# A change to a kernel

A Trainium2 kernel in raw Bass. Each change is traced through the code before it is run; then its result is given, and at the end why.

## The inputs

From the reference program:

~~~python
kernel_name = 'mk_flamingo_gated_d2_seqx_r8_2b9ef7'
~~~

The reference program's inputs, by name, type and shape:

~~~text
x: float32 [2, 512, 128]
ctx_1024: float32 [2, 77, 128]
mask_BxS2_bk0: bool [2, 77]
g_xattn: float32 [2]
g_ffn: float32 [2]
L0_xattn_Wq: float32 [128, 128]
L0_xattn_Wk: float32 [64, 128]
L0_xattn_Wv: float32 [128, 128]
L0_xattn_Wo: float32 [128, 128]
L0_xattn_lambda_q1: float32 [64]
L0_xattn_lambda_k1: float32 [64]
L0_xattn_lambda_q2: float32 [64]
L0_xattn_lambda_k2: float32 [64]
L0_ffn_Wr: float32 [128, 8]
L0_ffn_br: float32 [8]
L0_ffn_W1: float32 [8, 128, 512]
L0_ffn_b1: float32 [8, 512]
L0_ffn_W2: float32 [8, 512, 128]
L0_ffn_b2: float32 [8, 128]
L1_xattn_Wq: float32 [128, 1024]
L1_xattn_Wkv: float32 [128, 2048]
L1_xattn_Wo: float32 [1024, 128]
L1_xattn_bo: float32 [128]
L1_ffn_clip_x: float32 [1]
L1_ffn_clip_down: float32 [1]
L1_ffn_w_gate: float32 [352, 128]
L1_ffn_w_up: float32 [352, 128]
L1_ffn_w_down: float32 [128, 352]
~~~

## The kernel

This version passes the check below. Parts that the changes do not touch are left out, as marked.

~~~python
import math
from contextlib import ExitStack
import concourse.bass as bass
from concourse import mybir
F32 = mybir.dt.float32
F32R = mybir.dt.float32r
BF16 = mybir.dt.bfloat16
U8 = mybir.dt.uint8
ALU = mybir.AluOpType
ACT = mybir.ActivationFunctionType
AX = mybir.AxisListType.X
P = 128
B, N, D = 2, 512, 128
S = 77
T = B * N
NTILE = T // P
HD = D // 2
E, F = 8, 512
FT = F // P
H1, DH = 16, 64
INNER = H1 * DH
NI = INNER // P
HS = H1 * S
NB = -(-HS // P)
I = 352
IT = 3
ILAST = I - 2 * P
LAMBDA_INIT = 0.8 - 0.6 * math.exp(-0.3 * 12)
EPS = 1e-5
TOP_P = 0.8
QMAX = 127.0
MAGIC = 1.5 * 2.0 ** 23
NEG = -3.4028234663852886e38
CH_T0 = [0, 2, 5]
CH_NT = [2, 3, 3]
CAUSAL = S - N + 1
assert (N // P - 1) * P - 1 + CAUSAL <= 0, "rows before the last tile see no context token"
HG = [(0, 6), (6, 6), (12, 4)]
G3 = [(0, 3), (3, 3), (6, 2)]
EARLY = dict(ctxT=B * S, wkT2=2 * HD, wvT=D, woT=D, wq=D)
LATE = dict(b1T=E * FT, b2T=E, wr=E, gsc=6, br=E, bo=D, lam=4 * HD)
def ranges(widths):
    at, found = 0, {}
    for name, w in widths.items():
        found[name] = (at, at + w)
        at += w
    return found, at
def build(nc, x, early, late, mask, l1w_in, ffnw_in, experts, out):
    st = ExitStack()
    with st:
        def sb(name, shape, dt=F32):
            return st.enter_context(nc.sbuf_tensor(name, shape, dt))
        def sem(name):
            return st.enter_context(nc.semaphore(name))
        ps = st.enter_context(nc.psum_tensor("ps", [P, 8, 512], F32))
        gates_dram = nc.dram_tensor("gates_dram", (E, T), F32).ap()
        ident = sb("ident", [P, P])
# ... lines 58 to 63 left out
        def of(t, at, name):
            return t[:, at[name][0]:at[name][1]]
# ... lines 66 to 68 left out
        gth = sb("gth", [P, 6])
# ... lines 70 to 85 left out
        VV = sb("VV", [S, B, 2, D])
# ... lines 87 to 104 left out
        G = sb("G", [P, 2, T])
# ... lines 106 to 123 left out
        VOT = sb("VOT", [P, B, H1 * S])
        VO = sb("VO", [P, B, NB, D])
        usum = sb("usum", [P, B])
        urow = sb("urow", [P, B, D])
        tbo = sb("tbo", [P, D])
        SC = sb("SC", [P, B, H1, S])
        PR = sb("PR", [P, B, H1 * S])
        PT = sb("PT", [P, NB, P])
# ... lines 132 to 135 left out
        PTB = [PT, SC[:].rearrange("p b h s -> p (b h s)")[:, 0:NB * P].rearrange("p (j d) -> p j d", d=P)]
# ... lines 137 to 155 left out
        hq = l1w[:, 0:IT * T].rearrange("p (i t) -> p i t", i=IT)
        hmx = sb("hmx", [P, IT * 2])
        hmxr = sb("hmxr", [P, 1])
        hmxa = sb("hmxa", [P, 1])
        sh = sb("sh", [P, 1])
        shi = sb("shi", [P, 1])
        hqb = kv1T[:].rearrange("p a i b -> p (a i b)")[:, 0:IT * T // 2].bitcast(BF16).rearrange(
            "p (i t) -> p i t", i=IT)
        otmp = xT[:].rearrange("p (t d) -> p t d", d=D)
        names = """acc_zero x_loaded0 x_loaded1 x_loaded2 early_loaded late_loaded mask_loaded l1wa_loaded l1wb_loaded
            ffnw_loaded pool_const mask_ready dve_step pool_step
            lam_summed tanh_ready lam_exp tgli_ready kv0_ready kv0_evac a0_ready a0_evac_a a0_evac_d vv_evac
            ve_ready rstd_ready xn_ready xt_ready xt_evac sc0_ready nmx0_ready exp0_ready w_ready wt_ready wt_evac
            pv_ready sq_ready rms_ready x1_ready x2t_ready xhi_ready xlo_ready xt2_evac
            logit_ready lgsub_ready lgexp_ready gate_ready gt_ready gt_evac gt_stored
            prep_ready pevac_a pevac_d usum_ready u_ready urow_ready row_added
            vw_ready vw_evac acct_ready x2_ready vo_ready vo_evac
            wmx_ready wqf_ready wq_ready wq_evac sd_ready sd_evac
            sc1_ready sc1_masked nmx1_ready exp1_ready pr_ready pt_ready pt_evac_a pt_evac_d pv1_ready x3_ready
            xmx_ready xmxa_ready sxi_ready qf_a qf_d qt_ready q_ready gu_ready sl_ready h_ready hmx_ready hmxa_ready
            shi_ready hqf_ready hqf_ready_p hqb_ready dn_ready o_ready out_ready_p out_ready_d out_stored
            raw_loaded0 raw_loaded1 g_loaded0 g_loaded1 whi_ready w1_split w2_split up_done h32_ready hi_ready
            b1_ready lo_dve lo_pool down_done y_mul y_done""".split()
        s = {n: sem(n) for n in names}
        LAG = 2
        POOL_LO = [(0, 1), (1, 1), (3, 1)]
        def on_pool(e, ft, ci):
            return (ft, ci) in POOL_LO and not (fixed(e) and (e, ft) == (E - 1, FT - 1))
        def lo_count(e, ft, ci):
            pool = on_pool(e, ft, ci)
            before = [(f, c) for f in range(FT) for c in range(2) if (f, c) < (ft, ci) and on_pool(e, f, c) == pool]
            each = len(POOL_LO) if pool else 2 * FT - len(POOL_LO)
            return s["lo_pool" if pool else "lo_dve"], each * e + len(before) + 1
        def h_slot(ft, ci):
            return (ft % 2) * 2 + ci
        def y_bank(slot, ci):
            return 4 + slot * 2 + ci
        def earlier(e, ft, back):
            m = ft - back
            return e + m // FT, m % FT, not (isinstance(e, int) and FT * e + m < 0)
        def fixed(e):
            return isinstance(e, int)
        def tok(c):
            return CH_T0[c] * P, CH_NT[c] * P
        PVB = [(3, 0), (4, 1), (5, 2)]
        X2B = [3, 4, 5]
        SCB = [[2, 3, 4], [5, 6, 7]]
        VOU = [(b, j0, nj) for b in range(B) for j0, nj in ((0, 4), (4, 4), (8, 2))]
        VOB = [0, 1]
        GUB = 2
        HQ_DVE, HQ_POOL = 0, 4
        PREP = ([("kT", a, n, 0) for a, n in G3] + [("A", a, n, par) for par in range(2) for a, n in G3]
                + [("vT", a, n, 0) for a, n in G3])
        VWORK = [("VOT", a, n, par) for par in range(2) for a, n in G3]
        def prep_copies(unit, bank, copy):
            kind, n0, cnt, par = unit
            if kind in ("kT", "vT"):
                dst = (kT1 if kind == "kT" else vT1)[:, n0:n0 + cnt, :]
                return copy(dst.rearrange("p i d -> p (i d)"), ps[:, bank, 0:cnt * B * S], 1.0)
            src = ps[:, bank, 0:cnt * B * S].rearrange("p (i b s) -> p i b s", b=B, s=S)
            dst = A1[:] if kind == "A" else VOT[:].rearrange("p b (h s) -> p b h s", s=S)
            dst = dst.rearrange("p b (i two) s -> p i two b s", two=2)[:, n0:n0 + cnt, par, :, :]
            return copy(dst, src, DH ** -0.5 if kind == "A" else 1.0)
        def vo_copies(v, copy):
            b, j0, nj = VOU[v]
            full = min(nj, HS // P - j0)
            last = copy(VO[:, b, j0:j0 + full, :].rearrange("p j d -> p (j d)"), ps[:, VOB[v % 2], 0:full * P], 1.0)
            if full < nj:
                w = HS % P
                last = copy(VO[0:w, b, j0 + full, :], ps[0:w, VOB[v % 2], full * P:(full + 1) * P], 1.0)
            return last
        def pt_copies_a(b, copy):
            dst, w = PTB[b], HS % P
            copy(dst[:, 0:4, :].rearrange("p j d -> p (j d)"), ps[:, 2, :], 1.0)
            copy(dst[:, 8, :], ps[:, 4, 0:P], 1.0)
            return copy(dst[0:w, 9, :], ps[0:w, 4, P:2 * P], 1.0)
        def pt_copies_d(b, copy):
            return copy(PTB[b][:, 4:8, :].rearrange("p j d -> p (j d)"), ps[:, 3, :], 1.0)
        block = st.enter_context(nc.Block())
        @block.sync
        def _(eng):
            xv = x.rearrange("b (t p) d -> p b t d", p=P)
            eng.dma_start(xs[:, 0:2, :], xv[:, :, 3, :]).then_inc(s["x_loaded0"], 16)
            eng.dma_start(early_sb[:], early).then_inc(s["early_loaded"], 16)
            eng.dma_start(xs[:, 2:5, :], xv[:, 0, 0:3, :]).then_inc(s["x_loaded1"], 16)
            eng.dma_start(xs[:, 5:8, :], xv[:, 1, 0:3, :]).then_inc(s["x_loaded2"], 16)
            eng.dma_start(late_sb[:], late).then_inc(s["late_loaded"], 16)
            eng.dma_start(l1w[:, 0:2 * INNER], l1w_in[:, 0:2 * INNER]).then_inc(s["l1wa_loaded"], 16)
            def load_expert(e, slot):
                if not fixed(e) or e >= 2:
                    eng.wait_ge(s["w2_split"], e - 1)
                eng.dma_start(raw[:, slot, :], experts[bass.ds(e, 1), :, :].rearrange("a p f -> p (a f)")).then_inc(
                    s[f"raw_loaded{slot}"], 16)
            def load_gates(e, slot):
                if not fixed(e) or e >= 2:
                    eng.wait_ge(s["y_mul"], 2 * (e - 1))
                eng.dma_start(G[:, slot, :], gates_dram[bass.ds(e, 1), :].broadcast_to([P, T])).then_inc(
                    s[f"g_loaded{slot}"], 16)
            load_expert(0, 0)
            eng.dma_start(l1w[:, 2 * INNER:], l1w_in[:, 2 * INNER:]).then_inc(s["l1wb_loaded"], 16)
            load_expert(1, 1)
            eng.dma_start(mask_u8[:].rearrange("p b s -> p (b s)"), mask).then_inc(s["mask_loaded"], 16)
            eng.dma_start(wf_raw[:], ffnw_in).then_inc(s["ffnw_loaded"], 16)
            load_expert(2, 0)
            load_expert(3, 1)
            eng.wait_ge(s["gt_evac"], 2)
            eng.dma_start(gates_dram, gateT[:]).then_inc(s["gt_stored"], 16)
            eng.wait_ge(s["gt_stored"], 16)
            load_gates(0, 0)
            load_gates(1, 1)
            with eng.Fori(2, E - 3, 2) as e:
                for slot in range(2):
                    load_gates(e + slot, slot)
                    load_expert(e + slot + 2, slot)
            load_gates(E - 2, 0)
            load_gates(E - 1, 1)
            ov = out.rearrange("b (t p) d -> p b t d", p=P)
            eng.wait_ge(s["out_ready_p"], 1)
            eng.dma_start(ov[:, :, 3, :], xs[:, 0:2, :]).then_inc(s["out_stored"], 16)
            eng.dma_start(ov[:, 0, 0:2, :], xs[:, 2:4, :]).then_inc(s["out_stored"], 16)
            eng.wait_ge(s["out_ready_d"], 1)
            eng.dma_start(ov[:, 0, 2, :], xs[:, 4, :]).then_inc(s["out_stored"], 16)
            eng.dma_start(ov[:, 1, 0:3, :], xs[:, 5:8, :]).then_inc(s["out_stored"], 16)
            eng.wait_ge(s["out_stored"], 64)
        @block.gpsimd
        def _(eng):
            steps = [0]
            def step(ins):
                steps[0] += 1
                ins.then_inc(s["pool_step"], 1)
                eng.wait_ge(s["pool_step"], steps[0])
            def inv_root(c, n):
                t0, nt = CH_T0[c], CH_NT[c]
                eng.wait_ge(s["ve_ready"], n)
                eng.tensor_tensor(rstd[:, t0:t0 + nt], ve[:, t0:t0 + nt], mhalf[:, t0:t0 + nt], ALU.pow).then_inc(
                    s["rstd_ready"], 1)
# ... lines 292 to 301 left out
            def split_low(e, slot):
                eng.wait_ge(s["whi_ready"], 2 * e + 1)
                if not fixed(e) or e >= 2:
                    eng.wait_ge(s["up_done"], 2 * FT * (e - 1))
                eng.tensor_tensor(w1lo[:, slot, :], raw[:, slot, 0:F], w1hi[:, slot, :].bitcast(F32),
                                  ALU.subtract).then_inc(s["w1_split"], 1)
                eng.wait_ge(s["whi_ready"], 2 * e + 2)
                if not fixed(e) or e >= 2:
                    eng.wait_ge(s["down_done"], 2 * FT * (e - 1))
                eng.tensor_tensor(w2lo[:, slot, :], raw[:, slot, F:], w2hi[:, slot, :].bitcast(F32),
                                  ALU.subtract).then_inc(s["w2_split"], 1)
            def inv_rms(c):
                t0, nt = CH_T0[c], CH_NT[c]
                eng.wait_ge(s["sq_ready"], c + 1)
                step(eng.tensor_scalar(ms[:, t0:t0 + nt], ss[:, t0:t0 + nt], 1.0 / D, EPS, ALU.mult, ALU.add))
                eng.tensor_tensor(rms[:, t0:t0 + nt], ms[:, t0:t0 + nt], mhalf[:, t0:t0 + nt], ALU.pow).then_inc(
                    s["rms_ready"], 1)
# ... lines 319 to 331 left out
            def expert(e, slot):
                for ft in range(FT):
                    if ft == 2 and (1 <= e < E - 1 if fixed(e) else True):
                        split_low(e + 1, 1 - slot)
                    for ci in range(2):
                        if on_pool(e, ft, ci):
                            hs = h_slot(ft, ci)
                            eng.wait_ge(s["hi_ready"], 2 * (FT * e + ft) + ci + 1)
                            eng.tensor_tensor(hlo[:, hs, :], h32[:, hs, :], hhi[:, hs, :].bitcast(F32),
                                              ALU.subtract).then_inc(s["lo_pool"], 1)
            expert(0, 0)
            expert(1, 1)
            with eng.Fori(2, E - 3, 2) as e:
                for slot in range(2):
                    expert(e + slot, slot)
            expert(E - 2, 0)
            expert(E - 1, 1)
            eng.wait_ge(s["wmx_ready"], 1)
            for c in range(7):
                w = D if c < 6 else I
                last = eng.tensor_scalar(wqf[:, c * D:c * D + w], wf_raw[:, c * D:c * D + w], winv[:, c:c + 1], MAGIC,
                                         ALU.mult, ALU.add)
            last.then_inc(s["wqf_ready"], 1)
            inv_root(0, 7)
            eng.wait_ge(s["x2_ready"], 3)
            for b in range(B):
                t0, nt = CH_T0[1 + b], CH_NT[1 + b]
                eng.wait_ge(s["urow_ready"], b + 1)
                eng.tensor_tensor(xs[:, t0:t0 + nt, :], xs[:, t0:t0 + nt, :],
                                  urow[:, b, :].unsqueeze(1).broadcast_to([P, nt, D]), ALU.add).then_inc(s["row_added"], 1)
            inv_root(1, 8)
            inv_root(2, 9)
            inv_root(0, 10)
            RMAX = bass.bass_isa.ReduceOp.absmax
            eng.wait_ge(s["xmx_ready"], 1)
            eng.partition_all_reduce(xmxa[:], xmx[:], P, RMAX).then_inc(s["xmxa_ready"], 1)
            eng.wait_ge(s["hmx_ready"], 1)
            eng.partition_all_reduce(hmxa[:], hmxr[:], P, RMAX).then_inc(s["hmxa_ready"], 1)
            eng.wait_ge(s["shi_ready"], 1)
            half, it = divmod(HQ_POOL, IT)
            t = slice(half * 512, (half + 1) * 512)
            eng.tensor_scalar(hq[:, it, t], hq[:, it, t], shi[:], MAGIC, ALU.mult, ALU.add).then_inc(s["hqf_ready_p"], 1)
            eng.wait_ge(s["o_ready"], 1)
            eng.tensor_tensor(xs[:, 0:4, :], xs[:, 0:4, :], otmp[:, 0:4, :], ALU.add).then_inc(s["out_ready_p"], 1)
        @block.scalar
        def _(eng):
            eng.wait_ge(s["kv0_ready"], 1)
            eng.activation(kv0T[:].rearrange("p a b -> p (a b)"), ps[:, 7, 0:2 * B * S], ACT.Copy).then_inc(s["kv0_evac"], 1)
            eng.wait_ge(s["late_loaded"], 16)
            eng.activation(gth[:, 0:4], gsc[:, 0:4], ACT.Tanh)
            eng.activation(gth[:, 4:6], gsc[:, 4:6], ACT.Tanh, scale=0.5).then_inc(s["tanh_ready"], 1)
            eng.wait_ge(s["a0_ready"], 1)
            eng.activation(A0[:, :, 0, :], ps[:, 6, 0:B * S].rearrange("p (b s) -> p b s", b=B), ACT.Copy,
                           scale=HD ** -0.5).then_inc(s["a0_evac_a"], 1)
            def xt_evac(c):
                t0, w = tok(c)
                eng.wait_ge(s["xt_ready"], c + 1)
                eng.activation(xT[:, t0:t0 + w], ps[:, c, 0:w], ACT.Copy).then_inc(s["xt_evac"], 1)
            def exps(c):
                eng.wait_ge(s["nmx0_ready"], c + 1)
                for j in range(CH_NT[c]):
                    for h in range(2):
                        i = 2 * (CH_T0[c] + j) + h
                        last = eng.activation(E0[:, CH_T0[c] + j, h, :], ps[:, 3 + c, (2 * j + h) * S:(2 * j + h + 1) * S],
                                              ACT.Exp, bias=nmx0[:, i:i + 1], accum_out=se0[:, i:i + 1])
                last.then_inc(s["exp0_ready"], 1)
            def wt_evac(c):
                t0, nt = CH_T0[c], CH_NT[c]
                eng.wait_ge(s["wt_ready"], c + 1)
                eng.activation(wT[:, t0:t0 + nt, :].rearrange("p t d -> p (t d)"), ps[0:S, c, 0:nt * P],
                               ACT.Copy).then_inc(s["wt_evac"], 1)
            def squares(c):
                eng.wait_ge(s["pv_ready"], c + 1)
                for j in range(CH_NT[c]):
                    t = CH_T0[c] + j
                    last = eng.activation(sq[:, t, :], ps[:, PVB[c][0], j * D:(j + 1) * D], ACT.Square,
                                          accum_out=ss[:, t:t + 1])
                last.then_inc(s["sq_ready"], 1)
            def split_high(e, slot):
                eng.wait_ge(s[f"raw_loaded{slot}"], 8 * (e - slot) + 16)
                if not fixed(e) or e >= 2:
                    eng.wait_ge(s["up_done"], 2 * FT * (e - 1))
                eng.activation(w1hi[:, slot, :], raw[:, slot, 0:F], ACT.Copy).then_inc(s["whi_ready"], 1)
                if not fixed(e) or e >= 2:
                    eng.wait_ge(s["down_done"], 2 * FT * (e - 1))
                eng.activation(w2hi[:, slot, :], raw[:, slot, F:], ACT.Copy).then_inc(s["whi_ready"], 1)
            def copy(dst, src, scale):
                return eng.activation(dst, src, ACT.Copy, scale=scale)
            def prep_evacs(lo, hi):
                for u in range(lo, hi):
                    if u % 2 == 0:
                        eng.wait_ge(s["prep_ready"], u + 1)
                        prep_copies(PREP[u], 6, copy).then_inc(s["pevac_a"], 1)
            for c in range(3):
                xt_evac(c)
            vvp = ps[0:S, 5, :].rearrange("p (b a d) -> p b a d", b=B, a=2)
            eng.activation(VV[:, :, 0, :], vvp[:, :, 0, :], ACT.Copy)
            eng.wait_ge(s["tgli_ready"], 1)
            eng.activation(VV[:, :, 1, :], vvp[:, :, 1, :], ACT.Copy, scale=tgli[0:S, :]).then_inc(s["vv_evac"], 1)
            eng.wait_ge(s["lam_summed"], 1)
            eng.activation(lam_e[:], lam_s[:], ACT.Exp).then_inc(s["lam_exp"], 1)
# ... lines 433 to 447 left out
            for c in range(3):
                t0, w = tok(c)
                eng.wait_ge(s["x2t_ready"], c + 1)
                eng.activation(xhi[:, t0:t0 + w], ps[:, X2B[c], 0:w], ACT.Copy).then_inc(s["xhi_ready"], 1)
            for c in range(3):
                t0, w = tok(c)
                eng.wait_ge(s["xlo_ready"], c + 1)
                eng.activation(xT[:, t0:t0 + w], ps[:, X2B[c], 0:w], ACT.Copy).then_inc(s["xt2_evac"], 1)
            def expert(e, slot):
                eng.wait_ge(s["b1_ready"], e + 1)
                for ft in range(FT):
# ... lines 459 to 471 left out
                    if fixed(e) and (e, ft) == (1, 1):
                        for i in range(2):
                            eng.wait_ge(s["gt_ready"], i + 1)
                            eng.activation(gateT[:, i * 512:(i + 1) * 512], ps[0:E, 6 + i, :], ACT.Copy).then_inc(
                                s["gt_evac"], 1)
                    if ft == 2 and (1 <= e < E - 1 if fixed(e) else True):
# ... lines 478 to 485 left out
            for u, unit in enumerate(VWORK):
                eng.wait_ge(s["vw_ready"], u + 1)
                prep_copies(unit, u % 2, copy).then_inc(s["vw_evac"], 1)
            eng.wait_ge(s["xt_ready"], 4)
            eng.activation(xT[:, 0:2 * P], ps[:, 5, 0:2 * P], ACT.Copy).then_inc(s["xt_evac"], 1)
            eng.wait_ge(s["vw_evac"], len(VWORK))
            for b in range(B):
                eng.activation(PR[:, b, :], VOT[:, b, :], ACT.Copy, scale=1.0 / S, accum_out=usum[:, b:b + 1]).then_inc(
                    s["usum_ready"], 1)
            eng.wait_ge(s["usum_ready"], B)
            for h in range(H1):
                if h in [h0 for h0, nh in HG]:
                    eng.wait_ge(s["nmx1_ready"], [h0 for h0, nh in HG].index(h) + 1)
                last = eng.activation(PR[:, 0, h * S:(h + 1) * S], SC[:, 0, h, :], ACT.Exp, bias=nmx1[:, 0, h:h + 1],
                                      accum_out=se1[:, 0, h:h + 1])
            last.then_inc(s["exp1_ready"], 1)
            def vo_evacs(lo, hi):
                for v in range(lo, hi):
                    eng.wait_ge(s["vo_ready"], v + 1)
                    vo_copies(v, copy).then_inc(s["vo_evac"], 1)
            vo_evacs(0, 2)
            eng.wait_ge(s["nmx1_ready"], len(HG) + 1)
            eng.activation(PR[:, 1, :], SC[:, 1, :, :].rearrange("p h s -> p (h s)"), ACT.Exp).then_inc(s["exp1_ready"], 1)
            vo_evacs(2, 4)
            eng.wait_ge(s["pt_ready"], 1)
            pt_copies_a(0, copy).then_inc(s["pt_evac_a"], 1)
            vo_evacs(4, 6)
            eng.wait_ge(s["pt_ready"], 2)
            pt_copies_a(1, copy).then_inc(s["pt_evac_a"], 1)
            eng.wait_ge(s["wq_ready"], 1)
            for n in range(2):
                eng.activation(wguT[:, n, :, :].rearrange("p t d -> p (t d)"), ps[:, 6 + n, 0:IT * P], ACT.Copy, bias=-MAGIC)
            eng.activation(wdT[:, 0:2, :].rearrange("p t d -> p (t d)"), ps[:, 5, 0:2 * P], ACT.Copy, bias=-MAGIC)
            eng.activation(wdT[0:ILAST, 2, :], ps[0:ILAST, 5, 2 * P:3 * P], ACT.Copy, bias=-MAGIC).then_inc(s["wq_evac"], 1)
            eng.wait_ge(s["sd_ready"], 1)
            eng.activation(sdg[:], ps[:, 5, 3 * P:4 * P], ACT.Copy, scale=gth[:, 3:4]).then_inc(s["sd_evac"], 1)
            eng.wait_ge(s["sxi_ready"], 1)
            eng.activation(xn[:, 4:8, :], xn[:, 4:8, :], ACT.Copy, scale=sxi[:], bias=MAGIC).then_inc(s["qf_a"], 1)
            for u in range(2 * IT):
                half, it = divmod(u, IT)
# ... lines 526 to 529 left out
                eng.activation(sl[0:rows, u % 2, :], ps[0:rows, 2 * (u % 3) + GUB, :], ACT.Silu,
                               scale=gsx[0:rows, it:it + 1]).then_inc(s["sl_ready"], 1)
            eng.wait_ge(s["shi_ready"], 1)
            for u in range(2 * IT):
                if u not in (HQ_DVE, HQ_POOL):
                    half, it = divmod(u, IT)
                    rows = P if it < 2 else ILAST
                    hv = hq[0:rows, it, half * 512:(half + 1) * 512]
                    eng.activation(hv, hv, ACT.Copy, scale=shi[0:rows, :], bias=MAGIC).then_inc(s["hqf_ready"], 1)
        @block.tensor
        def _(eng):
            def tr(dst, src, n=P):
                return eng.transpose(dst, src, ident[0:n, 0:n])
            def mm(dst, lhsT, rhs, start=True, stop=True):
                return eng.matmul(dst, lhsT, rhs, start=start, stop=stop)
            eng.wait_ge(s["early_loaded"], 16)
            mm(ps[:, 7, 0:B * S], wkT2, ctxT)
            mm(ps[:, 7, B * S:2 * B * S], wvT, ctxT).then_inc(s["kv0_ready"], 1)
            for b in range(B):
                mm(ps[0:S, 5, b * 256:b * 256 + P], ctxT[:, b * S:(b + 1) * S], wvT)
# ... lines 550 to 556 left out
            def transposes(c, bank, n):
                eng.wait_ge(s["xn_ready"], n)
                for j in range(CH_NT[c]):
                    last = tr(ps[:, bank, j * P:(j + 1) * P], xn[:, CH_T0[c] + j, :])
                return last
            def batch(c, j):
                return j if c == 0 else c - 1
            def scores(c):
                eng.wait_ge(s["xt_evac"], c + 1)
                for j in range(CH_NT[c]):
                    t = CH_T0[c] + j
                    last = mm(ps[:, 3 + c, j * 2 * S:(j + 1) * 2 * S], xT[:, t * P:(t + 1) * P],
                              A0[:, batch(c, j), :, :].rearrange("p h s -> p (h s)"))
                last.then_inc(s["sc0_ready"], 1)
            def attend(c):
                eng.wait_ge(s["w_ready"], c + 1)
                for j in range(CH_NT[c]):
                    last = tr(ps[0:S, c, j * P:(j + 1) * P], Wt[:, CH_T0[c] + j, :])
                last.then_inc(s["wt_ready"], 1)
                eng.wait_ge(s["wt_evac"], c + 1)
                for a in range(2):
                    for j in range(CH_NT[c]):
                        last = mm(ps[:, PVB[c][a], j * P:(j + 1) * P], wT[:, CH_T0[c] + j, :], VV[:, batch(c, j), a, :])
                last.then_inc(s["pv_ready"], 1)
# ... lines 581 to 594 left out
            def prep(lo, hi):
                for u in range(lo, hi):
                    if u == 0:
                        eng.wait_ge(s["l1wa_loaded"], 16)
                    if u == 3 * len(G3):
                        eng.wait_ge(s["l1wb_loaded"], 16)
                    if u == len(G3):
                        eng.wait_ge(s["pevac_a"], (u + 1) // 2)
                        eng.wait_ge(s["pevac_d"], u // 2)
                    elif u >= 2:
                        eng.wait_ge(s["pevac_a" if u % 2 == 0 else "pevac_d"], (u - 2) // 2 + 1)
                    products(PREP[u], 6 + u % 2).then_inc(s["prep_ready"], 1)
            def vwork(lo, hi):
                for u in range(lo, hi):
                    if u == 0:
                        eng.wait_ge(s["h32_ready"], 2 * (FT * (E - 1) + 3))
                    if u >= 2:
                        eng.wait_ge(s["vw_evac"], u - 1)
                    products(VWORK[u], u % 2).then_inc(s["vw_ready"], 1)
# ... lines 614 to 633 left out
            def up(e, ft, slot):
# ... lines 635 to 645 left out
                for ci in range(2):
# ... lines 647 to 649 left out
                    mm(dst, wh, xlo[:, t], False, False)
                    mm(dst, wl, xhi[:, t], False, True).then_inc(s["up_done"], 1)
            def down(e, ft, slot):
                if ft == 0:
# ... lines 654 to 659 left out
                for ci in range(2):
# ... lines 661 to 664 left out
                    mm(dst, wh, hlo[:, hs, :], False, False)
                    mm(dst, wl, hhi[:, hs, :], False, ft == FT - 1).then_inc(s["down_done"], 1)
            def expert(e, slot):
                for ft in range(FT):
# ... lines 669 to 672 left out
                    if fixed(e) and (e, ft) == (0, 1):
                        eng.wait_ge(s["pevac_d"], len(PREP) // 2)
                        for t in range(NTILE):
                            last = mm(ps[:, 7, t * E:(t + 1) * E], xT[:, t * P:(t + 1) * P], wr_sb)
# ... lines 677 to 699 left out
            def vo(lo, hi):
                for v in range(lo, hi):
                    b, j0, nj = VOU[v]
                    if v < 2:
                        eng.wait_ge(s["vw_evac"], len(VWORK))
                    else:
                        eng.wait_ge(s["vo_evac"], v - 1)
                    for m in range(nj):
                        w = min(P, HS - (j0 + m) * P)
                        last = tr(ps[0:w, VOB[v % 2], m * P:(m + 1) * P], VOT[:, b, (j0 + m) * P:(j0 + m) * P + w])
                    last.then_inc(s["vo_ready"], 1)
            def transposed_probs(b):
                eng.wait_ge(s["pr_ready"], b + 1)
                if b == 1:
                    eng.wait_ge(s["pt_evac_a"], 1)
                    eng.wait_ge(s["pt_evac_d"], 1)
                for j in range(NB):
                    w = min(P, HS - j * P)
                    last = tr(ps[0:w, 2 + j // 4, (j % 4) * P:(j % 4 + 1) * P], PR[:, b, j * P:j * P + w])
                last.then_inc(s["pt_ready"], 1)
            transposes(0, 5, 7).then_inc(s["xt_ready"], 1)
            eng.wait_ge(s["xt_evac"], 4)
            eng.wait_ge(s["x2_ready"], 3)
            for b in range(B):
                for gi, (h0, nh) in enumerate(HG):
                    mm(ps[:, SCB[b][gi], 0:nh * S], xT[:, b * P:(b + 1) * P],
                       A1[:, b, h0:h0 + nh, :].rearrange("p h s -> p (h s)")).then_inc(s["sc1_ready"], 1)
            vo(0, 2)
            eng.wait_ge(s["wqf_ready"], 1)
            eng.wait_ge(s["sc1_masked"], 6)
            for n in range(2):
                for t in range(IT):
                    c = n * IT + t
                    tr(ps[:, 6 + n, t * P:(t + 1) * P], wqf[:, c * D:(c + 1) * D])
            for t in range(IT):
                w = P if t < 2 else ILAST
                last = tr(ps[0:w, 5, t * P:(t + 1) * P], wqf[:, 6 * D + t * P:6 * D + t * P + w])
            last.then_inc(s["wq_ready"], 1)
            mm(ps[:, 5, 3 * P:4 * P], wsc[:, 6:7].broadcast_to([P, P]), ident[:]).then_inc(s["sd_ready"], 1)
            vo(2, 4)
            transposed_probs(0)
            vo(4, 6)
            eng.wait_ge(s["usum_ready"], B)
            eng.wait_ge(s["vo_evac"], len(VOU))
            for b in range(B):
                last = mm(ps[:, 1, b * P:(b + 1) * P], usum[:, b:b + 1].broadcast_to([P, P]), ident[:])
            last.then_inc(s["u_ready"], 1)
            transposed_probs(1)
            eng.wait_ge(s["urow_ready"], B)
            for b in range(B):
                eng.wait_ge(s["pt_evac_a"], b + 1)
                eng.wait_ge(s["pt_evac_d"], b + 1)
                for j in range(NB):
                    w = min(P, HS - j * P)
                    last = mm(ps[:, b, 0:P], PTB[b][0:w, j, :], VO[0:w, b, j, :], j == 0, j == NB - 1)
                last.then_inc(s["pv1_ready"], 1)
            eng.wait_ge(s["wq_evac"], 1)
            eng.wait_ge(s["sd_evac"], 1)
            eng.wait_ge(s["x3_ready"], B)
            for half in range(2):
                eng.wait_ge(s["qf_d" if half == 0 else "qf_a"], 1)
                for j in range(4):
                    last = tr(ps[:, half, j * P:(j + 1) * P], xn[:, 4 * half + j, :])
                last.then_inc(s["qt_ready"], 1)
            for u in range(2 * IT):
                half, it = divmod(u, IT)
                rows = P if it < 2 else ILAST
# ... lines 767 to 772 left out
            for half in range(2):
                eng.wait_ge(s["hqb_ready"], IT * (half + 1))
                for t in range(4 * half, 4 * half + 4):
                    for it in range(IT):
# ... lines 777 to 781 left out
        def _(eng):
            steps = [0]
            def step(ins):
                steps[0] += 1
                ins.then_inc(s["dve_step"], 1)
                return steps[0]
            def after(n):
                eng.wait_ge(s["dve_step"], n)
            def norm_stats(c):
                t0, nt = CH_T0[c], CH_NT[c]
                for j in range(t0, t0 + nt):
                    last = eng.bn_stats(stats[:, j, :], xs[:, j, :])
                after(step(last))
                for j in range(t0, t0 + nt):
                    last = eng.bn_aggr(mv[:, j, :], stats[:, j, :])
                after(step(last))
                eng.tensor_scalar(ve[:, t0:t0 + nt], mv[:, t0:t0 + nt, 1], EPS, None, ALU.add).then_inc(s["ve_ready"], 1)
            def normalise(c, n):
                eng.wait_ge(s["rstd_ready"], n)
                for j in range(CH_T0[c], CH_T0[c] + CH_NT[c]):
                    last = eng.tensor_scalar(xn[:, j, :], xs[:, j, :], mv[:, j, 0:1], rstd[:, j:j + 1],
                                             ALU.subtract, ALU.mult)
                return last
            def copy(dst, src, scale):
                if scale != 1.0:
                    return eng.tensor_scalar(dst, src, scale, None, ALU.mult)
                return eng.tensor_copy(dst, src)
            def prep_evacs(lo, hi):
                for u in range(lo, hi):
                    if u % 2 == 1:
                        eng.wait_ge(s["prep_ready"], u + 1)
                        prep_copies(PREP[u], 7, copy).then_inc(s["pevac_d"], 1)
            for c in range(3):
                eng.wait_ge(s[f"x_loaded{c}"], 16)
# ... lines 816 to 819 left out
            after(step(eng.tensor_tensor(lam_pr[:], lam_in[:, 0:2, :], lam_in[:, 2:4, :], ALU.mult)))
            eng.tensor_reduce(lam_s[:], lam_pr[:], AX, ALU.add).then_inc(s["lam_summed"], 1)
            eng.wait_ge(s["tanh_ready"], 1)
            eng.tensor_scalar(sig127[:], gth[:, 4:6], 0.5 / QMAX, 0.5 / QMAX, ALU.mult, ALU.add)
            tbo_step = step(eng.tensor_scalar(tbo[:], bo_bc, gth[:, 1:2], None, ALU.mult))
            eng.tensor_scalar(tgli[:], gth[:, 0:1], 1.0 - LAMBDA_INIT, None, ALU.mult).then_inc(s["tgli_ready"], 1)
            eng.wait_ge(s["a0_ready"], 1)
            eng.tensor_scalar(A0[:, :, 1, :], ps[:, 7, 0:B * S].rearrange("p (b s) -> p b s", b=B), HD ** -0.5, None,
                              ALU.mult).then_inc(s["a0_evac_d"], 1)
            normalise(2, 3).then_inc(s["xn_ready"], 1)
            def row_max(c):
                nt = CH_NT[c]
                eng.wait_ge(s["sc0_ready"], c + 1)
                eng.tensor_reduce(nmx0[:, 2 * CH_T0[c]:2 * (CH_T0[c] + nt)],
                                  ps[:, 3 + c, 0:nt * 2 * S].rearrange("p (h s) -> p h s", s=S), AX, ALU.max,
                                  negate=True).then_inc(s["nmx0_ready"], 1)
            def weights(c):
                t0, nt = CH_T0[c], CH_NT[c]
                eng.wait_ge(s["exp0_ready"], c + 1)
                after(step(eng.reciprocal(rc0[:, 2 * t0:2 * (t0 + nt)], se0[:, 2 * t0:2 * (t0 + nt)])))
                ev = E0[:, t0:t0 + nt, :, :].rearrange("p t h s -> p (t h) s")
                after(step(eng.tensor_tensor(ev, ev, rc0[:, 2 * t0:2 * (t0 + nt)].unsqueeze(2).broadcast_to([P, 2 * nt, S]),
                                             ALU.mult)))
                eng.scalar_tensor_tensor(Wt[:, t0:t0 + nt, :], E0[:, t0:t0 + nt, 1, :], nlam[:],
                                         E0[:, t0:t0 + nt, 0, :], ALU.mult, ALU.add).then_inc(s["w_ready"], 1)
            def residual1(c):
                eng.wait_ge(s["rms_ready"], c + 1)
                for j in range(CH_NT[c]):
                    t = CH_T0[c] + j
                    last = eng.scalar_tensor_tensor(xs[:, t, :], ps[:, PVB[c][1], j * P:(j + 1) * P], rms[:, t:t + 1],
                                                    xs[:, t, :], ALU.mult, ALU.add)
                last.then_inc(s["x1_ready"], 1)
                eng.wait_ge(s["x1_ready"], c + 1)
                norm_stats(c)
# ... lines 854 to 871 left out
            def low_input(c):
                t0, w = tok(c)
                eng.wait_ge(s["xhi_ready"], c + 1)
                eng.tensor_tensor(xlo[:, t0:t0 + w], ps[:, X2B[c], 0:w], xhi[:, t0:t0 + w].bitcast(F32),
                                  ALU.subtract).then_inc(s["xlo_ready"], 1)
            normalise(2, 6).then_inc(s["xn_ready"], 1)
            for c in range(3):
# ... lines 879 to 881 left out
            pe_ = pr[:].unsqueeze(3).broadcast_to([P, NTILE, E, E])
            def router(part):
                if part == 1:
                    eng.wait_ge(s["logit_ready"], 1)
# ... lines 886 to 888 left out
                    eng.tensor_tensor(lg[:], lg[:], lmx[:].unsqueeze(2).broadcast_to([P, NTILE, E]),
                                      ALU.subtract).then_inc(s["lgsub_ready"], 1)
                if part == 2:
                    eng.wait_ge(s["lgexp_ready"], 1)
# ... lines 893 to 905 left out
            def bias_of(e, slot):
                eng.tensor_scalar(b1cur[:, slot, :], b1T[:, bass.ds(FT * e, FT)], 1.0, None, ALU.mult).then_inc(
                    s["b1_ready"], 1)
            def expert(e, slot):
                for ft in range(FT):
                    for ci in range(2):
# ... lines 912 to 918 left out
                        if not on_pool(e, ft, ci):
                            eng.wait_ge(s["hi_ready"], n)
                            eng.tensor_tensor(hlo[:, hs, :], h32[:, hs, :], hhi[:, hs, :].bitcast(F32),
                                              ALU.subtract).then_inc(s["lo_dve"], 1)
                    if ft == 2 and (1 <= e < E - 1 if fixed(e) else True):
                        bias_of(e + 1, 1 - slot)
# ... lines 925 to 941 left out
            def take_y(e, slot, ci):
                eng.wait_ge(s[f"g_loaded{slot}"], 8 * (e - slot) + 16)
                t = slice(ci * 512, (ci + 1) * 512)
                eng.wait_ge(s["down_done"], 2 * (FT * e + FT - 1) + ci + 1)
                if not fixed(e) or e >= 1:
                    eng.wait_ge(s["y_done"], 2 * (e - 1) + ci + 1)
                eng.scalar_tensor_tensor(ytmp[:, ci, :], ps[:, y_bank(slot, ci), :], b2T[:, bass.ds(e, 1)],
                                         G[:, slot, t], ALU.add, ALU.mult).then_inc(s["y_mul"], 1)
                eng.wait_ge(s["y_mul"], 2 * e + ci + 1)
                eng.tensor_tensor(acc[:, t], acc[:, t], ytmp[:, ci, :], ALU.add).then_inc(s["y_done"], 1)
            eng.wait_ge(s["acc_zero"], 1)
            bias_of(0, 0)
# ... lines 954 to 963 left out
            for n, (t0, t1) in enumerate(((0, 2), (2, 4), (4, 8))):
                eng.wait_ge(s["acct_ready"], 1 if t1 <= 4 else 2)
                eng.scalar_tensor_tensor(xs[:, t0:t1, :], ps[:, 2 + t0 // 4, (t0 % 4) * P:(t0 % 4 + t1 - t0) * P].rearrange(
                    "p (t d) -> p t d", d=D), gth[:, 2:3], xs[:, t0:t1, :], ALU.mult, ALU.add).then_inc(s["x2_ready"], 1)
                if n == 0:
                    eng.wait_ge(s["x2_ready"], 1)
# ... lines 970 to 974 left out
            def masked(b, gi):
                h0, nh = HG[gi]
                eng.wait_ge(s["sc1_ready"], 3 * b + gi + 1)
                eng.tensor_tensor(SC[:, b, h0:h0 + nh, :], ps[:, SCB[b][gi], 0:nh * S].rearrange("p (h s) -> p h s", s=S),
                                  maskadd[:, b, :].unsqueeze(1).broadcast_to([P, nh, S]), ALU.add).then_inc(
                    s["sc1_masked"], 1)
            def normalised_probs(b):
                eng.wait_ge(s["exp1_ready"], b + 1)
                after(step(eng.reciprocal(rc1[:, b, :], se1[:, b, :])))
                prv = PR[:, b, :].rearrange("p (h s) -> p h s", s=S)
                eng.tensor_tensor(prv, prv, rc1[:, b, :].unsqueeze(2).broadcast_to([P, H1, S]), ALU.mult).then_inc(
                    s["pr_ready"], 1)
            for gi, (h0, nh) in enumerate(HG):
                masked(0, gi)
                eng.wait_ge(s["sc1_masked"], gi + 1)
                eng.tensor_reduce(nmx1[:, 0, h0:h0 + nh], SC[:, 0, h0:h0 + nh, :], AX, ALU.max, negate=True).then_inc(
                    s["nmx1_ready"], 1)
            for gi in range(len(HG)):
                masked(1, gi)
            eng.wait_ge(s["sc1_masked"], 2 * len(HG))
            after(step(eng.tensor_reduce(nmx1[:, 1, :], SC[:, 1, :, :], AX, ALU.max)))
            eng.tensor_tensor(SC[:, 1, :, :], SC[:, 1, :, :], nmx1[:, 1, :].unsqueeze(2).broadcast_to([P, H1, S]),
                              ALU.subtract).then_inc(s["nmx1_ready"], 1)
            normalised_probs(0)
            eng.wait_ge(s["exp1_ready"], 2)
            after(step(eng.tensor_reduce(se1[:, 1, :], PR[:, 1, :].rearrange("p (h s) -> p h s", s=S), AX, ALU.add)))
            normalised_probs(1)
            eng.wait_ge(s["u_ready"], 1)
            for b in range(B):
                eng.scalar_tensor_tensor(urow[:, b, :], ps[:, 1, b * P:(b + 1) * P], gth[:, 1:2], tbo[:],
                                         ALU.mult, ALU.add).then_inc(s["urow_ready"], 1)
            eng.wait_ge(s["pt_ready"], 1)
            pt_copies_d(0, copy).then_inc(s["pt_evac_d"], 1)
            for c in (1, 2):
                eng.wait_ge(s["row_added"], c)
                norm_stats(c)
            eng.wait_ge(s["pt_ready"], 2)
            pt_copies_d(1, copy).then_inc(s["pt_evac_d"], 1)
            normalise(1, 8)
            after(step(normalise(2, 9)))
            n_xmx = step(eng.tensor_reduce(xmx[:, 0:1], xn[:, 2:8, :], mybir.AxisListType.XY, ALU.max,
                                           apply_absolute_value=True))
            after(x2b)
            for b in range(B):
                eng.wait_ge(s["pv1_ready"], b + 1)
                eng.scalar_tensor_tensor(xs[:, b, :], ps[:, b, 0:P], gth[:, 1:2], xs[:, b, :], ALU.mult, ALU.add).then_inc(
                    s["x3_ready"], 1)
            eng.wait_ge(s["x3_ready"], B)
            norm_stats(0)
            after(step(normalise(0, 10)))
            after(n_xmx)
            eng.tensor_reduce(xmx[:, 1:2], xn[:, 0:2, :], mybir.AxisListType.XY, ALU.max, apply_absolute_value=True).then_inc(
                s["xmx_ready"], 1)
            eng.wait_ge(s["xmxa_ready"], 1)
            after(step(eng.scalar_tensor_tensor(sx[:], xmxa[:, 0:1], xmxa[:, 1:2], sig127[:, 0:1], ALU.max, ALU.mult)))
            eng.reciprocal(sxi[:], sx[:]).then_inc(s["sxi_ready"], 1)
            eng.wait_ge(s["sxi_ready"], 1)
            eng.tensor_scalar(xn[:, 0:4, :], xn[:, 0:4, :], sxi[:], MAGIC, ALU.mult, ALU.add).then_inc(s["qf_d"], 1)
            eng.tensor_scalar(gsx[:], wsc[:, 0:6], sx[:], None, ALU.mult)
            eng.memset(hmx[:], 0.0)
            for half in range(2):
                eng.wait_ge(s["qt_ready"], half + 1)
                q = qT[:, half * 512:(half + 1) * 512]
                after(step(eng.tensor_scalar(q, ps[:, half, :], MAGIC, QMAX, ALU.subtract, ALU.min)))
                eng.tensor_scalar(q, q, -QMAX - 1.0, None, ALU.max).then_inc(s["q_ready"], 1)
            def largest(u):
                half, it = divmod(u, IT)
                rows = P if it < 2 else ILAST
                eng.wait_ge(s["h_ready"], u + 1)
                return step(eng.tensor_reduce(hmx[0:rows, u:u + 1], hq[0:rows, it, half * 512:(half + 1) * 512], AX, ALU.max,
                                              apply_absolute_value=True))
            for u in range(2 * IT):
                half, it = divmod(u, IT)
                rows = P if it < 2 else ILAST
                hv = hq[0:rows, it, half * 512:(half + 1) * 512]
                eng.wait_ge(s["sl_ready"], u + 1)
                eng.scalar_tensor_tensor(hv, ps[0:rows, 2 * (u % 3) + GUB + 1, :], gsx[0:rows, 3 + it:4 + it],
                                         sl[0:rows, u % 2, :], ALU.mult, ALU.mult).then_inc(s["h_ready"], 1)
                if u >= 1:
                    n = largest(u - 1)
            n = largest(2 * IT - 1)
            after(n)
            eng.tensor_reduce(hmxr[:], hmx[:], AX, ALU.max).then_inc(s["hmx_ready"], 1)
            eng.wait_ge(s["hmxa_ready"], 1)
            after(step(eng.tensor_tensor(sh[:], hmxa[:], sig127[:, 1:2], ALU.mult)))
            eng.reciprocal(shi[:], sh[:]).then_inc(s["shi_ready"], 1)
            eng.wait_ge(s["sd_evac"], 1)
            sd_step = step(eng.tensor_scalar(sdgs[:], sdg[:], sh[:], None, ALU.mult))
            eng.wait_ge(s["shi_ready"], 1)
            scaled = 0
            for u in range(2 * IT):
                half, it = divmod(u, IT)
                rows = P if it < 2 else ILAST
                t = slice(half * 512, (half + 1) * 512)
                if u == HQ_DVE:
                    after(step(eng.tensor_scalar(hq[:, it, t], hq[:, it, t], shi[:], MAGIC, ALU.mult, ALU.add)))
                elif u == HQ_POOL:
                    eng.wait_ge(s["hqf_ready_p"], 1)
                else:
                    scaled += 1
                    eng.wait_ge(s["hqf_ready"], scaled)
                after(step(eng.tensor_scalar(hqb[0:rows, it, t], hq[0:rows, it, t], MAGIC, QMAX, ALU.subtract, ALU.min)))
                eng.tensor_scalar(hqb[0:rows, it, t], hqb[0:rows, it, t], -QMAX - 1.0, None, ALU.max).then_inc(
                    s["hqb_ready"], 1)
            after(sd_step)
            for half in range(2):
                eng.wait_ge(s["dn_ready"], half + 1)
                o = otmp[:, 4 * half:4 * half + 4, :]
                eng.tensor_tensor(o, ps[:, half, :].rearrange("p (t d) -> p t d", d=D),
                                  sdgs[:].unsqueeze(1).broadcast_to([P, 4, D]), ALU.mult).then_inc(s["o_ready"], 1)
            eng.wait_ge(s["o_ready"], 2)
            eng.tensor_tensor(xs[:, 4:8, :], xs[:, 4:8, :], otmp[:, 4:8, :], ALU.add).then_inc(s["out_ready_d"], 1)
def kernel(**inputs):
    import numpy as _np
    import concourse.bacc as _bacc
    from concourse import mybir as _mybir
    from concourse.bass_utils import run_bass_kernel_spmd as _run
    a = {k: _np.asarray(v) for k, v in inputs.items()}
    def rows(v):
        v = v.reshape(1, -1)
        return _np.broadcast_to(v, (P, v.shape[1]))
    def tiles(w):
        return w.reshape(-1, P, w.shape[1]).transpose(1, 0, 2).reshape(P, -1)
    def padded(w):
        return tiles(_np.concatenate([w, _np.ones((IT * P - I, D), w.dtype)]))
# ... lines 1100 to 1118 left out
    for name, v in sent.items():
        v = _np.ascontiguousarray(v)
        arrays[f"in_{name}"] = v
        args.append(nc.dram_tensor(f"in_{name}", v.shape, _mybir.dt.from_np(v.dtype), kind="ExternalInput").ap())
    args.append(nc.dram_tensor("out_0", (B, N, D), F32, kind="ExternalOutput").ap())
# ... lines 1124 to 1127 left out
~~~

## The check

Each version is built for the chip and then run in the instruction-level simulator with its race detector on. The run must end, and the outputs must be finite and agree with the reference within bounds. A version can fail by a data race, a semaphore race, a deadlock, NaN or inf, wrong values, a read of memory that it has not written, or a refusal by the build. The simulator fills memory that was never written with NaN and refuses most reads of bytes that still belong to an earlier tile.

## Change 1, to the kernel above

~~~diff
--- before.py
+++ after.py
@@ -168,7 +168,7 @@
             ve_ready rstd_ready xn_ready xt_ready xt_evac sc0_ready nmx0_ready exp0_ready w_ready wt_ready wt_evac
             pv_ready sq_ready rms_ready x1_ready x2t_ready xhi_ready xlo_ready xt2_evac
             logit_ready lgsub_ready lgexp_ready gate_ready gt_ready gt_evac gt_stored
-            prep_ready pevac_a pevac_d usum_ready u_ready urow_ready row_added
+            prep_ready pevac_a pevac_d usum_ready u_ready urow_evac row_added
             vw_ready vw_evac acct_ready x2_ready vo_ready vo_evac
             wmx_ready wqf_ready wq_ready wq_evac sd_ready sd_evac
             sc1_ready sc1_masked nmx1_ready exp1_ready pr_ready pt_ready pt_evac_a pt_evac_d pv1_ready x3_ready
@@ -227,10 +227,12 @@
         def pt_copies_a(b, copy):
             dst, w = PTB[b], HS % P
             copy(dst[:, 0:4, :].rearrange("p j d -> p (j d)"), ps[:, 2, :], 1.0)
+            if b == 0:
+                copy(dst[:, 4:8, :].rearrange("p j d -> p (j d)"), ps[:, 3, :], 1.0)
             copy(dst[:, 8, :], ps[:, 4, 0:P], 1.0)
             return copy(dst[0:w, 9, :], ps[0:w, 4, P:2 * P], 1.0)
-        def pt_copies_d(b, copy):
-            return copy(PTB[b][:, 4:8, :].rearrange("p j d -> p (j d)"), ps[:, 3, :], 1.0)
+        def pt_copy_d(copy):
+            return copy(PTB[1][:, 4:8, :].rearrange("p j d -> p (j d)"), ps[:, 3, :], 1.0)
         block = st.enter_context(nc.Block())
         @block.sync
         def _(eng):
@@ -353,10 +355,11 @@
                                          ALU.mult, ALU.add)
             last.then_inc(s["wqf_ready"], 1)
             inv_root(0, 7)
+            eng.wait_ge(s["urow_evac"], 1)
+            step(eng.tensor_tensor(urow[:], urow[:], tbo[:].unsqueeze(1).broadcast_to([P, B, D]), ALU.add))
             eng.wait_ge(s["x2_ready"], 3)
             for b in range(B):
                 t0, nt = CH_T0[1 + b], CH_NT[1 + b]
-                eng.wait_ge(s["urow_ready"], b + 1)
                 eng.tensor_tensor(xs[:, t0:t0 + nt, :], xs[:, t0:t0 + nt, :],
                                   urow[:, b, :].unsqueeze(1).broadcast_to([P, nt, D]), ALU.add).then_inc(s["row_added"], 1)
             inv_root(1, 8)
@@ -503,6 +506,9 @@
                 for v in range(lo, hi):
                     eng.wait_ge(s["vo_ready"], v + 1)
                     vo_copies(v, copy).then_inc(s["vo_evac"], 1)
+            eng.wait_ge(s["u_ready"], 1)
+            eng.activation(urow[:].rearrange("p b d -> p (b d)"), ps[:, 2, 0:B * P], ACT.Copy, scale=gth[:, 1:2]).then_inc(
+                s["urow_evac"], 1)
             vo_evacs(0, 2)
             eng.wait_ge(s["nmx1_ready"], len(HG) + 1)
             eng.activation(PR[:, 1, :], SC[:, 1, :, :].rearrange("p h s -> p (h s)"), ACT.Exp).then_inc(s["exp1_ready"], 1)
@@ -712,7 +718,6 @@
                 eng.wait_ge(s["pr_ready"], b + 1)
                 if b == 1:
                     eng.wait_ge(s["pt_evac_a"], 1)
-                    eng.wait_ge(s["pt_evac_d"], 1)
                 for j in range(NB):
                     w = min(P, HS - j * P)
                     last = tr(ps[0:w, 2 + j // 4, (j % 4) * P:(j % 4 + 1) * P], PR[:, b, j * P:j * P + w])
@@ -724,6 +729,11 @@
                 for gi, (h0, nh) in enumerate(HG):
                     mm(ps[:, SCB[b][gi], 0:nh * S], xT[:, b * P:(b + 1) * P],
                        A1[:, b, h0:h0 + nh, :].rearrange("p h s -> p (h s)")).then_inc(s["sc1_ready"], 1)
+            eng.wait_ge(s["usum_ready"], B)
+            eng.wait_ge(s["sc1_masked"], 3)
+            for b in range(B):
+                last = mm(ps[:, 2, b * P:(b + 1) * P], usum[:, b:b + 1].broadcast_to([P, P]), ident[:])
+            last.then_inc(s["u_ready"], 1)
             vo(0, 2)
             eng.wait_ge(s["wqf_ready"], 1)
             eng.wait_ge(s["sc1_masked"], 6)
@@ -737,18 +747,15 @@
             last.then_inc(s["wq_ready"], 1)
             mm(ps[:, 5, 3 * P:4 * P], wsc[:, 6:7].broadcast_to([P, P]), ident[:]).then_inc(s["sd_ready"], 1)
             vo(2, 4)
+            eng.wait_ge(s["urow_evac"], 1)
             transposed_probs(0)
             vo(4, 6)
-            eng.wait_ge(s["usum_ready"], B)
+            transposed_probs(1)
             eng.wait_ge(s["vo_evac"], len(VOU))
             for b in range(B):
-                last = mm(ps[:, 1, b * P:(b + 1) * P], usum[:, b:b + 1].broadcast_to([P, P]), ident[:])
-            last.then_inc(s["u_ready"], 1)
-            transposed_probs(1)
-            eng.wait_ge(s["urow_ready"], B)
-            for b in range(B):
                 eng.wait_ge(s["pt_evac_a"], b + 1)
-                eng.wait_ge(s["pt_evac_d"], b + 1)
+                if b == 1:
+                    eng.wait_ge(s["pt_evac_d"], 1)
                 for j in range(NB):
                     w = min(P, HS - j * P)
                     last = mm(ps[:, b, 0:P], PTB[b][0:w, j, :], VO[0:w, b, j, :], j == 0, j == NB - 1)
@@ -999,17 +1006,11 @@
             eng.wait_ge(s["exp1_ready"], 2)
             after(step(eng.tensor_reduce(se1[:, 1, :], PR[:, 1, :].rearrange("p (h s) -> p h s", s=S), AX, ALU.add)))
             normalised_probs(1)
-            eng.wait_ge(s["u_ready"], 1)
-            for b in range(B):
-                eng.scalar_tensor_tensor(urow[:, b, :], ps[:, 1, b * P:(b + 1) * P], gth[:, 1:2], tbo[:],
-                                         ALU.mult, ALU.add).then_inc(s["urow_ready"], 1)
-            eng.wait_ge(s["pt_ready"], 1)
-            pt_copies_d(0, copy).then_inc(s["pt_evac_d"], 1)
             for c in (1, 2):
                 eng.wait_ge(s["row_added"], c)
                 norm_stats(c)
             eng.wait_ge(s["pt_ready"], 2)
-            pt_copies_d(1, copy).then_inc(s["pt_evac_d"], 1)
+            pt_copy_d(copy).then_inc(s["pt_evac_d"], 1)
             normalise(1, 8)
             after(step(normalise(2, 9)))
             n_xmx = step(eng.tensor_reduce(xmx[:, 0:1], xn[:, 2:8, :], mybir.AxisListType.XY, ALU.max,
@@ -1061,21 +1062,27 @@
             eng.wait_ge(s["sd_evac"], 1)
             sd_step = step(eng.tensor_scalar(sdgs[:], sdg[:], sh[:], None, ALU.mult))
             eng.wait_ge(s["shi_ready"], 1)
+            def h_part(u):
+                half, it = divmod(u, IT)
+                return slice(0, P if it < 2 else ILAST), it, slice(half * 512, (half + 1) * 512)
+            def clipped_below(u, n):
+                after(n)
+                h = hqb[h_part(u)]
+                eng.tensor_scalar(h, h, -QMAX - 1.0, None, ALU.max).then_inc(s["hqb_ready"], 1)
             scaled = 0
             for u in range(2 * IT):
-                half, it = divmod(u, IT)
-                rows = P if it < 2 else ILAST
-                t = slice(half * 512, (half + 1) * 512)
+                part = h_part(u)
                 if u == HQ_DVE:
-                    after(step(eng.tensor_scalar(hq[:, it, t], hq[:, it, t], shi[:], MAGIC, ALU.mult, ALU.add)))
+                    after(step(eng.tensor_scalar(hq[part], hq[part], shi[:], MAGIC, ALU.mult, ALU.add)))
                 elif u == HQ_POOL:
                     eng.wait_ge(s["hqf_ready_p"], 1)
                 else:
                     scaled += 1
                     eng.wait_ge(s["hqf_ready"], scaled)
-                after(step(eng.tensor_scalar(hqb[0:rows, it, t], hq[0:rows, it, t], MAGIC, QMAX, ALU.subtract, ALU.min)))
-                eng.tensor_scalar(hqb[0:rows, it, t], hqb[0:rows, it, t], -QMAX - 1.0, None, ALU.max).then_inc(
-                    s["hqb_ready"], 1)
+                n = step(eng.tensor_scalar(hqb[part], hq[part], MAGIC, QMAX, ALU.subtract, ALU.min))
+                if u >= 1:
+                    clipped_below(u - 1, n - 1)
+            clipped_below(2 * IT - 1, n)
             after(sd_step)
             for half in range(2):
                 eng.wait_ge(s["dn_ready"], half + 1)
~~~

### Trace

1. Hunks in order.
- Names: `urow_ready` becomes `urow_evac`.
- Copies: `pt_copies_a` also copies bank 3 for b = 0; `pt_copy_d` serves only `PTB[1]`.
- Pool: waits `urow_evac`, adds `tbo` into `urow` under `step`; the `urow_ready` waits go.
- ScalarE: copies bank 2 columns 0:256 to `urow`, scaled by `gth[:, 1:2]`, before `vo_evacs(0, 2)`.
- TensorE: `transposed_probs(1)` drops its `pt_evac_d` wait; the `usum` products move from bank 1 to bank 2, before `vo(0, 2)`; `urow_evac` is waited for before `transposed_probs(0)`; the `urow_ready` wait goes; `pt_evac_d` is waited for at 1, when b == 1.
- VectorE: `urow` and `pt_copies_d(0)` go; one `pt_copy_d` stays.
- VectorE: the `hqb` clipping is pipelined by one unit.

2. Names. In the printed code `urow_ready` had one list entry, one VectorE increment and waits on Pool and TensorE; the diff removes them all. `pt_copies_d` had two callers, one removed and one renamed. The semaphore total is unchanged. No stale name is printed.

3. Is bank 2 free for the early product? Its last writer was `mm(ps[:, SCB[0][0], 0:nh * S]...)`, read by `masked(0, 0)`. TensorE waits `sc1_masked` >= 3. VectorE increments it at `masked(0,0)`, `(0,1)`, `(0,2)`, so 3 means that the reads of banks 2, 3 and 4 are done. VectorE then reads only banks 5, 6, 7 through `masked(1, gi)`. The older `x2_ready` reads of banks 2 and 3 are closed by `eng.wait_ge(s["x2_ready"], 3)` ahead of the scores. Bank 2 is free, without a collision.

4. Are the product's inputs ready? `usum[:, b]` comes from ScalarE's accumulator output with one `usum_ready` per b; TensorE waits for 2. Each of the two matmuls is a start-and-stop product in its own 128 columns: 0:128, then 128:256. The second `start` clears written-bits of bank 2, but nothing accumulates onto the first, and the data stays. The values equal the old ones.

5. ScalarE copy. `eng.wait_ge(s["u_ready"], 1)` comes before the read of `ps[:, 2, 0:B * P]`, 256 columns, into `urow` flattened to 256. A Copy with an SBUF [P, 1] scale already appears for `sdg`. Is `gth[:, 1:2]`, written by ScalarE itself, visible? The second Tanh carries `tanh_ready`; VectorE waits for it, then increments `tgli_ready`, which ScalarE waits for before `VV[:, :, 1, :]`. ScalarE is strict FIFO, so the first Tanh is behind that increment too. The scale is settled.

6. Can these waits form a cycle? ScalarE gives `usum_ready` 2, does 16 exponentials needing `nmx1_ready` 3, then waits for `u_ready`. TensorE needs `usum_ready` 2 and `sc1_masked` 3; the latter precedes `nmx1_ready` 3 in VectorE's loop and needs only score products already issued. TensorE then runs `vo(0, 2)`, and ScalarE evacuates it after the `urow` copy. `exp1_ready` 2 needs `nmx1_ready` 4, which VectorE gives before `normalised_probs(0)`. No edge returns to the `u` product.

7. Pool. `urow_evac` has one increment and is waited for at 1. The add reads `tbo`, a VectorE result under `tbo_step`, and Pool waits on no `dve_step`. Is it ordered? `weights(c)` calls `after(step(...))` with a count above `tbo_step`, so VectorE saw `tbo` complete long before its `sc1_masked` increments. Those lead to TensorE, `u_ready`, ScalarE and `urow_evac`. The chain covers `tbo`. The operands are all SBUF fp32, so Pool may use them; the shapes are [P, 2, 128] on each side.

8. The Pool add is followed by `eng.wait_ge(s["pool_step"], steps[0])`, which also covers reads across its cores. Does a loop spoil the static count? The printed `expert` and `split_low` on Pool never call `step`, so the `Fori` adds none. Then b = 0 updates `xs` tiles 2:5 and b = 1 tiles 5:8, after `x2_ready` 3. The result is `xs + (g*u + tbo)`, as before.

9. Pool progress. `inv_root(0, 7)` and `wqf_ready` come before the new wait, so TensorE's `xn_ready` 7 and `wqf_ready` do not hang on `urow`. `row_added` 1 and 2 need `urow_evac` and `x2_ready` 3, both reachable. VectorE's `norm_stats(1)` and `(2)` follow, and Pool's `inv_root(1, 8)` and `(2, 9)` answer them.

10. `transposed_probs(0)` writes banks 2, 3, 4. Bank 2 was last read by the `urow` copy, closed by `eng.wait_ge(s["urow_evac"], 1)`. Banks 3 and 4 are covered by `sc1_masked` 6. For b = 0 ScalarE now copies bank 2 to `PT` 0:4, bank 3 to 4:8 and bank 4 to 8 and 9, incrementing on the last copy of its FIFO. VectorE no longer reads bank 3 for b = 0, so the dropped `pt_evac_d` wait guarded nothing. `pt_evac_a` 1 releases all three banks to `transposed_probs(1)`.

11. For b = 1, ScalarE copies banks 2 and 4 while VectorE copies bank 3: different banks. The destination is the flat `SC` range 0:1280. VectorE's part, 512:1024, lies within batch 0's 1232 columns, last read by exponentials behind `exp1_ready` 1. ScalarE's tail reaches 48 columns of batch 1, whose exponential is behind `exp1_ready` 2, `pr_ready` 2 and `pt_ready` 2.

12. Could VectorE now stall before `pt_ready` 2? That needs `pr_ready` 2, already given, and `pt_evac_a` 1, which ScalarE gives after `vo_evacs(2, 4)` and `pt_ready` 1. TensorE's `vo(4, 6)` needs `vo_evac` 3 and 4, given before that. Nothing there needs VectorE.

13. Final products. b = 0 writes bank 0 after `vo_evac` 6 and `pt_evac_a` 1. b = 1 writes bank 1 after `pt_evac_a` 2 and `pt_evac_d` 1, the single `pt_copy_d` increment. Bank 1 no longer holds `u`, so `vo_evac` 6 covers its last reader. The removed `urow_ready` wait guarded only the old bank 1 read.

14. Clipping. Let the scaling of u = 0 be step k. The min of u = 0 is k+1, of u = 1 k+2, of u = 5 k+6. At u = 1, `clipped_below(0, n - 1)` waits k+1; at u = 3, unit 2 waits k+3; after the loop, unit 5 waits k+6. Only u = 0 scales on VectorE, and its extra step precedes its own min, so `n - 1` is always the previous min. `h_part` gives rows 0:128, or 0:96 for it = 2, matching the old slices.

15. `hqb_ready` still rises in unit order. TensorE's 3 means units 0 to 2, and 6 means all. `hqf_ready` counts 1, 2, 3, 4 match ScalarE's units 1, 2, 3, 5. `dve_step` has only VectorE as incrementer, so a wait at n - 1 with n in flight cannot be met by another source.

16. Left-out lines include possible aliases of `PT` or `PR` and the place where `tbo_step` may be used; the verdict does not rest on them. The riskiest new access is the product into bank 2 among live scores, closed by `eng.wait_ge(s["sc1_masked"], 3)` before it and `urow_evac` after it. The next is Pool's read of `tbo`, closed by the chain in step 7. No fault was found, so the forecast is a pass.

Verdict before the run: it passes the check (chance of passing: 90 in 100).

### Result

The version passed the check.

## Why change 1 passed

A near version failed with a data race:

~~~text
PsumBankConflict: PSUM bank conflict (core 0): PE WRITE(ps) and the earlier Activation READ(ps) both use PSUM bank 0, partitions 0-31, and nothing orders them: the earlier instruction is Activation instruction #169 and engine PE is only synchronized with Activation instructions through #168.
Prior Instruction I-773 : ACT Activation wait:S[vo_ready]>=5 out=[dt.float32@VO_set+1792:[[2560, 128], [1, 512]]] in=[dt.float32@ps_set:[[4096, 128], [1, 512]], 0, 1, 0] func=ActivationFunctionType.Copy  update:S[vo_evac]++1
[cut]
~~~

From that version to this one:

~~~diff
--- before.py
+++ after.py
@@ -752,4 +752,5 @@
             vo(4, 6)
             transposed_probs(1)
+            eng.wait_ge(s["vo_evac"], len(VOU))
             for b in range(B):
                 eng.wait_ge(s["pt_evac_a"], b + 1)
~~~

The easiest place to break is TensorE's reuse of bank 0 in the final products. The change removes the `usum` product in bank 1 and its `urow_ready` wait. The line left in front of the loop is `eng.wait_ge(s["vo_evac"], len(VOU))`, a wait for 6.

The near version lacks it. Its message names the Activation read with `wait:S[vo_ready]>=5`, output `VO_set+1792` and input at the start of `ps_set`. That is v = 4: batch 1, j0 = 4, 1280 + 512 = 1792, read from `VOB[0]`, bank 0. The PE write is likely the first b = 0 product into `ps[:, b, 0:P]`.

There `pt_evac_a` 1 reaches only `pt_copies_a(0)`, likely #168, ahead of `vo_evacs(4, 6)` in ScalarE's queue. The transposes of `PR` in `transposed_probs(1)` use banks 2 to 4 and wait only for `pr_ready` 2 and `pt_evac_a` 1, so they add no wait on that read. The rule is in the message and a skill page: two engines on one bank and quadrant need an order. With the wait for 6, all `VO` copies finish before either bank is rewritten, and before `VO` is read as an operand.

The new `u` product in bank 2 is closed by `sc1_masked` 3 before it and `urow_evac` after ScalarE's read. Pool's `tbo` add waits for `urow_evac`.

The trace in hindsight. Step 13 decided it: b = 0 writes bank 0 "after `vo_evac` 6 and `pt_evac_a` 1", and bank 1's last reader is covered by the same 6. The near run confirms that `pt_evac_a` alone is too early. Steps 3 and 10 close the move into bank 2. Step 7 rests partly on left-out lines: `weights` is printed, its calls are not. The pass settles, for the simulator, the `tbo` order and the aliases that step 16 left open; a run on a chip is not run.

To carry over. When a product and its waits are removed between PSUM evacuations and the next writer of those banks, check that a wait still covers the last evacuation of each bank; an earlier increment from the same engine does not cover a later read.
